# Transformer block: layer norm, causal attention, gated feed-forward, output projection

A Trainium2 kernel in raw Bass, and a series of changes to it. Each change is traced through the code, then its result is given.

The token phase walks eight tiles of 512 tokens: the vector engine normalises, the tensor engine transposes and multiplies, and the query and key results are kept as high and low halves, with Pool forming differences between even and odd key blocks. The attention phase walks the heads two at a time. While one head is multiplied, the next head's row maxima are searched in chunks; a paired chunk takes odd scores plus the `Relu` of even minus odd, reduced by `tensor_tensor_reduce` into `row_max`. The maxima become a shift row for the exponent, and finished tiles are normalised and projected. Raw semaphores order every engine; the search is paced by `diff_ready`, `excess_ready`, `search_ready` and `search_used`.

## The inputs

The reference program's inputs, by name, type and shape:

~~~text
L0_attn_x: float32 [1, 4096, 512]
L0_attn_W_attn: float32 [1536, 512]
L0_attn_W_proj: float32 [512, 512]
L0_attn_w_std: float32 [16]
L0_attn_w_rec: float32 [16]
L0_ffn_gate_w: float32 [512, 1536]
L0_ffn_up_w: float32 [512, 1536]
L0_ffn_down_w: float32 [1536, 512]
L0_ffn_gate_scale: float32 [1536]
L0_ffn_up_scale: float32 [1536]
L0_ffn_down_scale: float32 [512]
~~~

## The kernel

This version passes the check below. Parts that the changes do not touch are left out, as marked.

~~~python
import math
import concourse.bass as bass
from concourse import mybir
from contextlib import ExitStack
F32 = mybir.dt.float32
F16 = mybir.dt.float16
BF16 = mybir.dt.bfloat16
F8 = mybir.dt.float8e4
ALU = mybir.AluOpType
ACT = mybir.ActivationFunctionType
AX = mybir.AxisListType
P = 128
T = 4096
C = 512
H = 16
D = C // H
R = 8
DS = D - R
I = 1536
CC = C // P
IT = I // P
QT = 512
NT = T // QT
TB = QT // P
NB = T // P
ROWS = 3 * D
THRESHOLD = 0.1
EPS = 1e-5
MASKED = -1e30
LIFT = 18 * math.log(2.0) * math.sqrt(D)
EXP_SCALE = 1.0 / math.sqrt(D)
XN_SCALE = 256.0
W_TOP = 4096.0
FUSE_TOP = 32768.0
FP8_SLACK = 1.0625
NQK = 2 * CC
NACC = NQK + 2 * TB
NPRE = 3 * CC
PAIR_PARTS = ((0, 0), (0, 1), (1, 0))
def token_phase(nc, a, keep, scratch):
    with ExitStack() as ctx:
        sem = lambda name: ctx.enter_context(nc.semaphore(name))
        sb = lambda name, shape, dt: ctx.enter_context(nc.sbuf_tensor(name, shape, dt))
# ... lines 44 to 79 left out
        ps = [ctx.enter_context(nc.psum_tensor(f"tok_ps{n}", [P, QT], F32)) for n in range(8)]
# ... lines 81 to 128 left out
        def slab_source(n):
            w, kind, c = slabs[n]
            if kind < 2:
                return w[c * P:(c + 1) * P, :]
            return w[c * 3 * P:(c + 1) * 3 * P, :].rearrange("(i p) n -> p i n", p=P)
        def slab_target(n):
            _, kind, c = slabs[n]
            if kind < 2:
                return gate_up[:, kind, c, :]
            return down[:, 3 * c:3 * c + 3, :].rearrange("p i n -> p (i n)")
        def by_head(flat):
            return flat.rearrange("p (h d) -> p h d", h=H)
# ... lines 141 to 143 left out
            def load_x(t):
                sp.dma_start(keep["x"][:, t * TB:(t + 1) * TB, :],
                             a["x"][t * QT:(t + 1) * QT, :].rearrange("(b p) c -> p b c", p=P))\
                    .then_inc(x_in[t], 16)
# ... lines 148 to 180 left out
        def _(pool):
            for name in ("ident", "ident16", "mask_kq", "mask_qk"):
                nc.gpsimd.memset(keep[name][:, :], 0.0).then_inc(const_zero, 1)
            pool.wait_ge(const_zero, 4)
            for name in ("ident", "ident16"):
# ... lines 186 to 195 left out
            nc.gpsimd.partition_all_reduce(peak[:, 1, 0:3], peak[:, 0, 0:3], P,
                                           bass.bass_isa.ReduceOp.max).then_inc(peak_all, 1)
            def block_differences(t, c, first=False):
                n, m = CC + c, t * CC + c
                even, odd = (qk_part[:, n % 2, :, :].rearrange("p k (j two q) -> p k j two q", two=2, q=P)
# ... lines 201 to 206 left out
                nc.gpsimd.tensor_tensor(wide, even[:, 0, :, :], odd[:, 0, :, :], ALU.subtract)\
                    .then_inc(kd_step, 1)
                pool.wait_ge(kd_step, t * (4 * CC) + (4 * c + 1))
                nc.gpsimd.tensor_tensor(wide, wide, even[:, 1, :, :], ALU.add).then_inc(kd_step, 1)
                pool.wait_ge(kd_step, t * (4 * CC) + (4 * c + 2))
                if c % 2 == 0 and not (first and c == 0):
                    pool.wait_ge(kd_saved, t * 64 + c // 2 * 32)
                nc.gpsimd.tensor_tensor(high, wide, odd[:, 1, :, :], ALU.subtract).then_inc(kd_step, 1)
                pool.wait_ge(kd_step, t * (4 * CC) + (4 * c + 3))
                nc.gpsimd.tensor_tensor(wide, wide, odd[:, 1, :, :], ALU.subtract).then_inc(kd_step, 1)
                pool.wait_ge(kd_step, t * (4 * CC) + (4 * c + 4))
                nc.gpsimd.tensor_tensor(kd_part[:, 1, c % 2, :], kd_wide[:, :], kd_part[:, 0, c % 2, :],
                                        ALU.subtract).then_inc(kd_ready, 1)
# ... lines 220 to 232 left out
        def _(pe):
            def transposes(t, c):
                if c == 0:
                    pe.wait_ge(xn_ready, t * TB + TB)
                if c >= 2:
                    pe.wait_ge(xt_high, t * CC + (c - 1))
                    pe.wait_ge(xt_low, t * CC + (c - 1))
                for b in range(TB):
                    mm = nc.tensor.transpose(turn[c % 2][:, b * P:(b + 1) * P],
                                             xn[:, b, c * P:(c + 1) * P], keep["ident"][:, :])
                mm.then_inc(turned, 1)
            def tile(t, first=False, last=False):
                pe.wait_ge(xt_high, t * CC + CC)
                pe.wait_ge(xt_low, t * CC + CC)
                for n in range(NQK + TB):
# ... lines 248 to 255 left out
                    for c in range(CC):
                        for m, (wp, xp) in enumerate(PAIR_PARTS):
# ... lines 258 to 263 left out
                            else:
                                b = n - NQK
                                mm = nc.tensor.matmul(acc[n % 2][:, :],
                                                      xt_part[:, xp, c, b * P:(b + 1) * P],
                                                      w_v[:, wp, c, :], **edge)
                    mm.then_inc(acc_ready, 1)
                if first:
                    pe.wait_ge(wide_act, CC)
                    pe.wait_ge(wide_pool, CC)
                for i in range(IT):
                    for k in (0, 1):
                        if i >= 2:
                            pe.wait_ge(fuse_ready if k else silu_ready, t * IT + (i - 1))
                        for c in range(CC):
                            for part in (0, 1):
                                mm = nc.tensor.matmul(gu[k][i % 2][:, :],
# ... lines 280 to 282 left out
                                                      stop=(c == CC - 1 and part == 1))
                        mm.then_inc(up_ready if k else gate_ready, 1)
                if first:
                    pe.wait_ge(wide_act, NPRE // 2)
                    pe.wait_ge(wide_pool, NPRE // 2)
                for b in range(TB):
# ... lines 289 to 293 left out
                    for i in range(IT):
# ... lines 295 to 299 left out
                        for part in (0, 1):
                            mm = nc.tensor.matmul(acc[n % 2][:, :],
                                                  fuse_part[:, part, i, b * P:(b + 1) * P],
                                                  down[:, i, :], start=(i == 0 and part == 0),
                                                  stop=(i == IT - 1 and part == 1))
                    mm.then_inc(acc_ready, 1)
                    if not last:
                        for c in ((0, 1), (2,), (3,), ())[b]:
                            transposes(t + 1, c)
            pe.wait_ge(const_done, 5)
            for c in range(CC):
                transposes(0, c)
            tile(0, first=True)
            with pe.Fori(1, NT - 1) as t:
                tile(t)
            tile(NT - 1, last=True)
        @block.scalar
        def _(act):
            def load_slab(n):
                kind = slabs[n][1]
                act.dma_start(stage[:, n % 2, :] if kind < 2
                              else stage[:, n % 2, :].rearrange("p (i n) -> p i n", i=3),
                              slab_source(n)).then_inc(slab_in[n % 2], 16)
            def cast_slab(n):
                act.wait_ge(slab_in[n % 2], 16 * (n // 2 + 1))
                if n >= 3 and n % 2:
                    act.wait_ge(wide_pool, n // 2)
                if n >= 2 and n % 2 == 0:
                    act.wait_ge(wide_act, n // 2)
                nc.scalar.activation(stage8[:, n % 2, :], stage[:, n % 2, :], ACT.Copy, saturate=False)\
                    .then_inc(slab_cast, 1)
                if n % 2 == 0:
                    act.wait_ge(slab_cast, n + 1)
                    nc.scalar.activation(slab_target(n), stage8[:, 0, :], ACT.Copy).then_inc(wide_act, 1)
                if n + 2 < NPRE:
                    act.wait_ge(slab_cast, n + 1)
                    if slabs[n][1] < 2:
                        act.wait_ge(slab_peak, n + 1)
                    load_slab(n + 2)
            def turn_high(t, c):
                act.wait_ge(turned, t * CC + (c + 1))
                nc.scalar.activation(xt_part[:, 0, c, :], turn[c % 2][:, :], ACT.Copy)\
                    .then_inc(xt_high, 1)
            def tile(t, first=False, last=False):
                for n in range(NQK):
                    act.wait_ge(acc_ready, t * NACC + (n + 1))
                    act.wait_ge(qk_saved[n % 2], t * (NQK // 2 * 32) + (n // 2 + 1) * 32)
                    if n >= CC + 2:
                        act.wait_ge(kd_step, t * (4 * CC) + (4 * (n - 2 - CC) + 4))
                    elif n < 2 and not first:
                        act.wait_ge(kd_step, t * (4 * CC) - (4 * (2 - n) - 4))
                    nc.scalar.activation(qk_part[:, n % 2, 0, :], acc[n % 2][:, :], ACT.Copy,
                                         scale=feat[:, 0, n % CC:n % CC + 1]).then_inc(high_ready, 1)
                    if first:
                        cast_slab(n)
                for b in range(TB):
                    act.wait_ge(acc_ready, t * NACC + (NQK + b + 1))
                    act.wait_ge(v_saved[b % 2], t * (TB // 2 * 16) + (b // 2 + 1) * 16)
                    nc.scalar.activation(v_parts[:, b % 2, :, 0, :], by_head(acc[b % 2][:, :]),
                                         ACT.Copy, scale=factor[:, 1:2]).then_inc(high_ready, 1)
                    act.wait_ge(v_left, t * TB + (b + 1))
                    nc.scalar.activation(v_parts[:, b % 2, :, 1, :], by_head(v_rest[:, b % 2, :]),
                                         ACT.Copy).then_inc(v_mid, 1)
                    if first:
                        cast_slab(NQK + b)
                for i in range(IT + 1):
                    if i < IT:
                        act.wait_ge(gate_ready, t * IT + (i + 1))
                        if i >= 2:
                            act.wait_ge(fuse_ready, t * IT + (i - 1))
                        nc.scalar.activation(gate[:, i % 2, :], gu[0][i % 2][:, :], ACT.Silu,
                                             scale=gu_scale[:, 0, i:i + 1]).then_inc(silu_ready, 1)
                    if i >= 1:
                        act.wait_ge(fuse_ready, t * IT + i)
                        nc.scalar.activation(fuse_part[:, 0, i - 1, :], fuse[:, (i - 1) % 2, :],
                                             ACT.Copy).then_inc(fuse_high, 1)
                    if first and i == TB * 2:
                        act.wait_ge(var_ready, 2)
                        nc.scalar.activation(root[:, TB:NB], var_eps[:, TB:NB], ACT.Sqrt)\
                            .then_inc(root_ready, 1)
                if not last:
                    for c in range(CC):
                        turn_high(t + 1, c)
# ... lines 383 to 409 left out
        def _(dve):
            steps = [0]
            def then_step(ins):
                steps[0] += 1
                ins.then_inc(step, 1)
                dve.wait_ge(step, steps[0])
            def refine_root(r, v, tmp):
                then_step(nc.vector.reciprocal(tmp, r))
                then_step(nc.vector.tensor_tensor(tmp, tmp, v, ALU.mult))
                then_step(nc.vector.tensor_tensor(tmp, tmp, r, ALU.add))
                then_step(nc.vector.tensor_scalar(r, tmp, 0.5, None, ALU.mult))
            def tile_stats(t):
                dve.wait_ge(x_in[t], 16)
                for b in range(TB):
                    ins = nc.vector.bn_stats(stats[:, b, :], keep["x"][:, t * TB + b, :])
                then_step(ins)
                for b in range(TB):
                    ins = nc.vector.bn_aggr(moments[:, t * TB + b, :], stats[:, b, :])
                then_step(ins)
            def variances(lo, hi):
                nc.vector.tensor_scalar(var_eps[:, lo:hi], moments[:, lo:hi, 1], EPS, None, ALU.add)\
                    .then_inc(var_ready, 1)
            def inverse_roots(lo, hi):
                r, tmp = root[:, lo:hi], rstd[:, lo:hi]
                refine_root(r, var_eps[:, lo:hi], tmp)
                then_step(nc.vector.reciprocal(tmp, r))
                then_step(nc.vector.tensor_scalar(tmp, tmp, XN_SCALE, None, ALU.mult))
            def normalise(t, b):
                nc.vector.tensor_scalar(xn[:, b, :], keep["x"][:, bass.ds(t * TB + b, 1), :]
                                        .rearrange("p b c -> p (b c)"),
                                        moments[:, bass.ds(t * TB + b, 1), 0],
                                        rstd[:, bass.ds(t * TB + b, 1)],
                                        ALU.subtract, ALU.mult).then_inc(xn_ready, 1)
            def turn_low(t, c):
                dve.wait_ge(xt_high, t * CC + (c + 1))
                nc.vector.tensor_tensor(xt_part[:, 1, c, :], turn[c % 2][:, :], xt_part[:, 0, c, :],
                                        ALU.subtract).then_inc(xt_low, 1)
            def slab_peaks(n):
                dve.wait_ge(slab_in[n % 2], 16 * (n // 2 + 1))
                nc.vector.tensor_reduce(slab_max[:, n:n + 1], stage[:, n % 2, :], AX.X, ALU.max,
                                        apply_absolute_value=True).then_inc(slab_peak, 1)
            def tile(t, first=False, last=False):
                for n in range(NQK):
                    dve.wait_ge(high_ready, t * (NQK + TB) + (n + 1))
# ... lines 454 to 539 left out
            for m in range(3):
                dve.wait_ge(raw_in[m], 16)
                ins = nc.vector.tensor_reduce(peak[:, 0, m:m + 1], raw[:, m, :, :]
                                              .rearrange("p c f -> p (c f)"), AX.X, ALU.max,
                                              apply_absolute_value=True)
            ins.then_inc(peak_ready, 1)
            low = [raw[:, m, :, :].rearrange("p c (h d) -> p c h d", h=H)[:, :, :, DS:D] for m in (0, 1)]
            for k, (m, u) in enumerate(((0, 1), (1, 0), (1, 1), (0, 0))):
# ... lines 548 to 552 left out
            for m in (0, 1):
                for c in range(CC):
                    ins = nc.vector.tensor_tensor(low[m][:, c, :, :], low_t[2 * m][:, c, :, :],
                                                  low_t[2 * m + 1][:, c, :, :], ALU.add)
                ins.then_inc(swapped, 1)
            dve.wait_ge(swapped, 2)
            dve.wait_ge(peak_all, 1)
# ... lines 560 to 572 left out
            for m in range(3):
# ... lines 574 to 580 left out
                if m == 0:
# ... lines 582 to 584 left out
                    refine_root(feat[:, 5:7, :], feat[:, 2:4, :], feat_step[:, :, :])
                    then_step(nc.vector.tensor_scalar(feat[:, 1, :], feat[:, 3, :], THRESHOLD, None,
                                                      ALU.is_gt))
                    then_step(nc.vector.tensor_tensor(feat[:, 7, :], feat[:, 4, :], feat[:, 1, :],
# ... lines 589 to 595 left out
                    then_step(nc.vector.tensor_tensor(feat[:, 5, :], feat[:, 5, :], feat[:, 6, :],
                                                      ALU.add))
                    then_step(nc.vector.tensor_scalar(feat[:, 0, :], feat[:, 5, :], factor[:, 1:2], None,
                                                      ALU.mult))
                    nc.vector.tensor_scalar(gu_scale[:, 0, :], gu_scale[:, 0, :],
                                            1.0 / XN_SCALE, None, ALU.mult).then_inc(factors_ready, 1)
            tile(0, first=True)
            with dve.Fori(1, NT - 1) as t:
                tile(t)
            tile(NT - 1, last=True)
def score_pairs():
    pairs = []
    for i in range(NT):
        for j in range(0, TB * i, 2):
            pairs.append((i, [(j, 0, 0, QT, False), (j + 1, 0, QT, QT, False)]))
        j = TB * i
        pairs.append((i, [(j, 0, 0, QT, True), (j + 1, P, QT, QT - P, True)]))
        pairs.append((i, [(j + 2, 2 * P, 0, QT - 2 * P, True), (j + 3, 3 * P, 2 * P, QT - 3 * P, True)]))
    return pairs
PAIR_WIDTH = 2 * (QT // P)
def max_chunks():
    chunks = []
    for r in range(NB):
        paired = r // 2 * 2
        for j in range(0, paired, PAIR_WIDTH):
            chunks.append(([r], j, min(PAIR_WIDTH, paired - j), True))
        if r % (2 * TB) == 2 * TB - 2:
            chunks.append((list(range(r - 2 * TB + 2, r + 1, 2)), None, 1, False))
        if r % TB == TB - 1:
            chunks.append(([r - 2, r], None, 2, False))
    return chunks
PAIRS = score_pairs()
CHUNKS = max_chunks()
NPAIR = len(PAIRS)
NIT = 2 * NPAIR
NCHUNK = len(CHUNKS)
PAIRED = [c for c in range(NCHUNK) if CHUNKS[c][3]]
NPAIRED = len(PAIRED)
paired_before = lambda c: sum(1 for p in PAIRED if p < c)
MAXIMA = NB // PAIR_WIDTH + 1
FIRST_SLOT = 4
LAST_SLOT = NPAIR - 6
PV_LAG = 2
OUT_LAG = 1
NP_BUF = 4
PACE = 2.3
LOADS = 9 * 16
RING = 3
HALF = H // 2
LAST_IT = HALF - 1
def width_of(n):
    return sum(st[3] for st in PAIRS[n % NPAIR][1])
def chunk_slots():
    blocks_of = lambda chunk: len(chunk[0]) * chunk[2]
    span = [width_of(n) if FIRST_SLOT <= n < LAST_SLOT else 0 for n in range(NPAIR)]
    total, done, slot, slots = sum(blocks_of(c) for c in CHUNKS), 0, FIRST_SLOT, []
    for chunk in CHUNKS:
        while (done + blocks_of(chunk) / 2) * sum(span) >= total * sum(span[:slot + 1]) and slot < LAST_SLOT - 1:
            slot += 1
        slots.append(slot)
        done += blocks_of(chunk)
    return slots
CHUNK_SLOT = chunk_slots()
def chunks_at(slot):
    return [c for c in range(NCHUNK) if CHUNK_SLOT[c] == slot]
def in_last_head(n, last):
    return last and n >= NPAIR
def split_of(n, last=False):
    width = width_of(n)
    if in_last_head(n, last):
        return min(width, 512)
    searched = sum((CHUNKS[c][2] * P // 2 if CHUNKS[c][3] else QT) + 100 for c in chunks_at(n % NPAIR))
    split = int((searched + width) / (1 + PACE)) // 32 * 32
    return width if width - split < 64 else split
def dve_before(n, last=False):
    return sum(1 for m in range(n) if width_of(m) > split_of(m, last))
NDVE = dve_before(NIT)
def tile_end(i):
    return (i + 1) * (i + 2) - 1
def tile_due(i):
    return tile_end(i) + 9 if i >= 0 else 0
def unit_slot(u):
    i, c = divmod(u, CC)
    return tile_due(i - 1) + (c + 1) * (tile_due(i) - tile_due(i - 1)) // CC
NUNIT = NT * CC
units_in = lambda slot: [u for u in range(NUNIT) if unit_slot(u) == slot]
pieces_in = lambda slot: [(i, slot - tile_due(i) - 3) for i in range(NT) if 0 <= slot - tile_due(i) - 3 < TB]
TAIL = tile_due(NT - 1) + 3 + TB + 1
def attention_phase(nc, a, keep, scratch, out):
    with ExitStack() as ctx:
        sem = lambda name: ctx.enter_context(nc.semaphore(name))
        sb = lambda name, shape, dt: ctx.enter_context(nc.sbuf_tensor(name, shape, dt))
        q_sb = [sb(f"q_sb{k}", [P, T], F16) for k in (0, 1)]
        k_sb = [sb(f"k_sb{k}", [P, T], F16) for k in (0, 1)]
        v_sb = [sb(f"v_sb{k}", [P, NB, P], BF16) for k in (0, 1)]
        probs = sb("probs", [P, NP_BUF, 2 * QT], F32)
        probs_low = sb("probs_low", [P, NP_BUF, 2 * QT], F16)
        out_sb = sb("out_sb", [P, 2, QT], F32)
        kd_sb = [sb(f"kd_sb{k}", [P, T // 2], F16) for k in (0, 1)]
        ticket = sb("ticket", [1, 4], F32)
        row_max = sb("row_max", [P, NB, MAXIMA], F32)
        excess = sb("excess", [P, 2, QT], F32)
        head_max = sb("head_max", [P, NB], F32)
        shift = sb("shift", [NB, P], F16)
        w_raw = probs[:, :, :].rearrange("p b q -> p (b q)")[:, 0:CC * C]
        w_proj = sb("w_proj_sb", [P, 2, CC, C], F16)
        w_peak = sb("w_peak", [P, 2], F32)
        w_factor = sb("w_factor", [P, 3], F32)
        parts = sb("parts", [P, RING, 4, QT], F32)
        attn = sb("attn", [P, 2, QT], F32)
        attn_part = sb("attn_part", [P, 2, 2, CC, QT], F16)
        scores = [ctx.enter_context(nc.psum_tensor(f"scores{n}", [P, 2 * QT], F32)) for n in (0, 1)]
        search = [ctx.enter_context(nc.psum_tensor(f"search{n}", [P, QT], F32)) for n in (0, 1)]
        out_ps = [ctx.enter_context(nc.psum_tensor(f"out_ps{n}", [P, QT], F32)) for n in (0, 1)]
        probs_high = probs[:, :, :].rearrange("p b q -> p (b q)").bitcast(BF16)\
            .rearrange("p (b q two) -> p b q two", b=NP_BUF, two=2)
        filled = sem("filled")
        qk_loaded = [sem("qk_loaded0"), sem("qk_loaded1")]
        v_loaded = [sem("v_loaded0"), sem("v_loaded1")]
        shift_loaded = [sem("shift_loaded0"), sem("shift_loaded1")]
        scores_ready = sem("scores_ready")
# ... lines 717 to 727 left out
        max_turned = sem("max_turned")
        shift_ready = sem("shift_ready")
        w_in = sem("w_in")
        peak_ready = sem("peak_ready")
        peak_all = sem("peak_all")
        w_step = sem("w_step")
        w_high = sem("w_high")
        w_split = sem("w_split")
        parts_in = [sem(f"parts_in{k}") for k in range(RING)]
        parts_added = sem("parts_added")
        out_step = sem("out_step")
        attn_ready = sem("attn_ready")
        attn_high = sem("attn_high")
        attn_low = sem("attn_low")
        proj_ready = sem("proj_ready")
        y_ready = sem("y_ready")
        y_saved = sem("y_saved")
        block = ctx.enter_context(nc.Block())
        def banks_of(base, c):
            if base is first and c % 2 == 1:
                return scores[0][:, 0:QT], scores[0][:, QT:2 * QT]
            return search[0], search[1]
        def pe_search_diff(pe, base, b, c):
            (r,), j, blocks, _ = CHUNKS[c]
            if c == 0:
                pe.wait_ge(qk_loaded[b], base["loads"][b])
                if base is not first:
                    pe.wait_ge(shift_ready, base["head"])
            if base is not first:
                pe.wait_ge(excess_ready, base["paired"] + paired_before(c))
            elif paired_before(c - 1) > 0:
                pe.wait_ge(excess_ready, paired_before(c - 1))
            width = blocks * P // 2
            nc.tensor.matmul(banks_of(base, c)[0][:, 0:width], q_sb[b][0:ROWS, r * P:(r + 1) * P],
                             kd_sb[b][0:ROWS, j * P // 2:j * P // 2 + width], start=True, stop=True)\
                .then_inc(diff_ready, 1)
        def pe_search(pe, base, b, c):
            rows, j, blocks, paired = CHUNKS[c]
            bank = banks_of(base, c)[1]
            if base is not first:
                pe.wait_ge(search_used, base["chunk"] + c)
            elif c >= 2:
                pe.wait_ge(search_used, c - 1)
            if paired:
                (r,), width = rows, blocks * P // 2
                odd = k_sb[b][0:ROWS, j * P:(j + blocks) * P]\
                    .rearrange("p (j two q) -> p j two q", two=2, q=P)[:, :, 1, :]
                mm = nc.tensor.matmul(bank[:, 0:width].rearrange("p (j q) -> p j q", q=P),
                                      q_sb[b][0:ROWS, r * P:(r + 1) * P], odd, start=True, stop=True)
            else:
                width = blocks * P
                for x, r in enumerate(rows):
                    nc.tensor.matmul(bank[:, x * width:(x + 1) * width], q_sb[b][0:ROWS, r * P:(r + 1) * P],
                                     k_sb[b][0:ROWS, (r + 1) * P - width:(r + 1) * P], start=True, stop=False)
                    mm = nc.tensor.matmul(bank[:, (x + 1) * width - P:(x + 1) * width], keep["ident16"][:, :],
                                          keep["mask_qk"][:, :], start=False, stop=True)
            mm.then_inc(search_ready, 1)
        def act_search(act, base, c):
            width, n = CHUNKS[c][2] * P // 2, paired_before(c)
            act.wait_ge(diff_ready, base["paired"] + (n + 1))
            if n >= 2:
                act.wait_ge(search_used, base["chunk"] + (PAIRED[n - 2] + 1))
            elif base is not first:
                act.wait_ge(search_used, base["chunk"] - (NCHUNK - PAIRED[n - 2] - 1))
            nc.scalar.activation(excess[:, n % 2, 0:width], banks_of(base, c)[0][:, 0:width], ACT.Relu)\
                .then_inc(excess_ready, 1)
        def dve_search(dve, base, c):
            rows, j, blocks, paired = CHUNKS[c]
            bank = banks_of(base, c)[1]
            dve.wait_ge(search_ready, base["chunk"] + (c + 1))
            if paired:
                width, n = blocks * P // 2, paired_before(c)
                dve.wait_ge(excess_ready, base["paired"] + (n + 1))
                nc.vector.memset(ticket[:, n % 4:n % 4 + 1], 0.0)
                ins = nc.vector.tensor_tensor_reduce(excess[:, n % 2, 0:width], excess[:, n % 2, 0:width],
                                                     bank[:, 0:width], 1.0, MASKED, ALU.add, ALU.max,
                                                     row_max[:, rows[0], j // PAIR_WIDTH:j // PAIR_WIDTH + 1])
            else:
                ins = nc.vector.reduce_max(row_max[:, rows[0]:rows[-1] + 1:2, MAXIMA - 1],
                                           bank[:, :].rearrange("p (r q) -> p r q", q=blocks * P), AX.X)
            ins.then_inc(search_used, 1)
        def dve_max(dve, base):
            dve.wait_ge(search_used, base["chunk"] + NCHUNK)
            nc.vector.reduce_max(head_max[:, :], row_max[:, :, :], AX.X).then_inc(max_ready, 1)
        def pe_turn(pe, base):
            pe.wait_ge(max_ready, base["head"] + 1)
            nc.tensor.transpose(search[0][0:NB, 0:P], head_max[:, :], keep["ident"][:, :])\
                .then_inc(max_turned, 1)
        def dve_shift(dve, base, b):
            dve.wait_ge(max_turned, base["head"] + 1)
            dve.wait_ge(shift_loaded[1 - b], base["shifts"][1 - b])
            nc.vector.tensor_scalar(shift[:, :], search[0][0:NB, 0:P], -1.0, LIFT, ALU.mult, ALU.add)\
                .then_inc(shift_ready, 1)
        def sp_shift(sp, base, b):
            sp.wait_ge(shift_ready, base["head"] + 1)
            sp.dma_start(q_sb[b][ROWS:ROWS + 1, :],
                         shift[:, :]).then_inc(shift_loaded[b], 16)
        def sp_load(sp, head, b):
            rows = bass.ds(head * D, D)
            for at, part in ((0, 0), (1, 0), (2, 1)):
                sp.dma_start(q_sb[b][at * D:(at + 1) * D, :], scratch["qk"][0, part, rows, :])\
                    .then_inc(qk_loaded[b], 16)
            for at, part in ((0, 0), (1, 1), (2, 0)):
                sp.dma_start(k_sb[b][at * D:(at + 1) * D, :], scratch["qk"][1, part, rows, :])\
                    .then_inc(qk_loaded[b], 16)
                sp.dma_start(kd_sb[b][at * D:(at + 1) * D, :], scratch["kd"][part, rows, :])\
                    .then_inc(qk_loaded[b], 16)
        def sp_load_v(sp, head, b):
            sp.dma_start(v_sb[b][:, :, :], scratch["v"].rearrange("(n p) h m -> p n h m", p=P)
                         [:, :, bass.ds(head, 1), :].rearrange("p n h m -> p n (h m)"))\
                .then_inc(v_loaded[b], 16)
        def search_base(it, s):
            b = 1 - s
            return {"chunk": it * (2 * NCHUNK) + (s + 1) * NCHUNK,
                    "paired": (it * 2 + (s + 1)) * NPAIRED, "head": it * 2 + (s + 1),
                    "loads": {b: it * LOADS + (1 if s == 0 else 2) * LOADS},
                    "shifts": {s: it * 16 + 16}}
        first = {"chunk": 0, "paired": 0, "head": 0, "loads": {0: LOADS}, "shifts": {1: 0}}
        @block.gpsimd
        def _(pool):
            for b in (0, 1):
                nc.gpsimd.memset(k_sb[b][ROWS:ROWS + 1, :], 1.0).then_inc(filled, 1)
                pool.wait_ge(filled, b + 1)
            nc.gpsimd.memset(row_max[:, :, :], MASKED).then_inc(filled, 1)
            pool.wait_ge(peak_ready, 1)
            nc.gpsimd.partition_all_reduce(w_peak[:, 1:2], w_peak[:, 0:1], P,
                                           bass.bass_isa.ReduceOp.max).then_inc(peak_all, 1)
            def low_part(it, n, last=False):
                pool.wait_ge(exp_done, it * NIT + (n + 1))
                pool.wait_ge(pv_done, it * NIT + (n + 1))
                width = split_of(n, last)
                nc.gpsimd.tensor_tensor(probs_low[:, n % NP_BUF, 0:width], probs[:, n % NP_BUF, 0:width],
                                        probs_high[:, n % NP_BUF, 0:width, 1], ALU.subtract)\
                    .then_inc(low_pool, 1)
# ... lines 862 to 874 left out
        def _(pe):
            pe.sem_inc(pv_done, NP_BUF)
            pe.wait_ge(filled, 3)
            for c in range(NCHUNK):
                if CHUNKS[c][3]:
# ... lines 880 to 882 left out
            def score_pair(it, n):
# ... lines 884 to 890 left out
                for j, q0, col, width, diag in steps:
# ... lines 892 to 895 left out
                    if diag:
                        mm = nc.tensor.matmul(out[:, 0:P], keep["ident16"][:, :],
                                              keep["mask_kq"][:, :], start=False, stop=True)
                mm.then_inc(scores_ready, 1)
            def product_step(it, n, x, last=False):
                head, k = divmod(n, NPAIR)
                s = head % 2
# ... lines 903 to 919 left out
                if x == len(steps) - 1:
                    mm.then_inc(pv_done, 1)
            def slot(it, n, last=False):
                if n + 1 < NIT or not last:
                    score_pair(it, n + 1)
# ... lines 925 to 944 left out
            for n in range(NPAIR, NPAIR + TAIL):
# ... lines 946 to 950 left out
                for i, b in pieces_in(n - NPAIR):
# ... lines 952 to 958 left out
                    for c in range(CC):
                        for p, (ap, wp) in enumerate(PAIR_PARTS):
                            mm = nc.tensor.matmul(search[m % 2][:, :],
                                                  attn_part[:, i % 2, ap, c, b * P:(b + 1) * P],
                                                  w_proj[:, wp, c, :], start=(c == 0 and p == 0),
                                                  stop=(c == CC - 1 and p == 2))
                    mm.then_inc(proj_ready, 1)
        @block.vector
        def _(dve):
# ... lines 968 to 978 left out
            nc.vector.scalar_tensor_tensor(out=w_proj[:, 1, :, :].rearrange("p c f -> p (c f)"),
                                           in0=w_raw, scalar=w_factor[:, 0:1],
                                           in1=w_proj[:, 0, :, :].rearrange("p c f -> p (c f)"),
                                           op0=ALU.mult, op1=ALU.subtract).then_inc(w_split, 1)
            dve.wait_ge(filled, 3)
            for c in range(NCHUNK):
                dve_search(dve, first, c)
            dve_max(dve, first)
            dve.wait_ge(max_turned, 1)
            nc.vector.tensor_scalar(shift[:, :], search[0][0:NB, 0:P], -1.0, LIFT, ALU.mult, ALU.add)\
                .then_inc(shift_ready, 1)
            def slot(it, n, last=False):
                head, k = divmod(n, NPAIR)
                base = None if last and head == 1 else search_base(it, head)
# ... lines 993 to 1020 left out
            def normalised_low(u):
                i, c = divmod(u, CC)
                dve.wait_ge(attn_high, u + 1)
                nc.vector.tensor_tensor(attn_part[:, i % 2, 1, c, :], attn[:, u % 2, :],
                                        attn_part[:, i % 2, 0, c, :], ALU.subtract)\
                    .then_inc(attn_low, 1)
# ... lines 1027 to 1045 left out
        def _(act):
            act.sem_inc(out_copied, 2)
            def exp_pair(it, n):
                act.wait_ge(scores_ready, it * NIT + (n + 1))
                act.wait_ge(pv_done, it * NIT + (n + 1))
                nc.scalar.activation(probs[:, n % NP_BUF, 0:width_of(n)], scores[n % 2][:, 0:width_of(n)],
                                     ACT.Exp, scale=EXP_SCALE).then_inc(exp_done, 1)
            def copy_output(it, n):
                head, k = divmod(n, NPAIR)
                i = PAIRS[k][0]
                if k < NPAIR - 1 and PAIRS[k + 1][0] == i:
                    return
                tile = head * NT + i
                act.wait_ge(pv_done, it * NIT + (n + 1 + NP_BUF))
                act.wait_ge(out_saved[tile % 2], it * (NT * 16) + (tile // 2 + 1) * 16)
                nc.scalar.activation(out_sb[:, tile % 2, :], out_ps[tile % 2][:, :], ACT.Copy)\
                    .then_inc(out_copied, 1)
# ... lines 1063 to 1070 left out
            LAG = PV_LAG + OUT_LAG
            for n in range(LAG):
                exp_pair(0, n)
            def slot(it, n):
                for at, lo, hi in ((n - 1, 1, None), (n, 0, 1)):
                    head, k = divmod(at, NPAIR)
                    for c in ([c for c in chunks_at(k) if CHUNKS[c][3]][lo:hi] if head < 2 else []):
                        act_search(act, {"chunk": it * (2 * NCHUNK) + (head + 1) * NCHUNK,
                                         "paired": (it * 2 + (head + 1)) * NPAIRED}, c)
                    if at == n - 1:
                        copy_output(it, n - LAG)
# ... lines 1082 to 1101 left out
        def _(sp):
# ... lines 1103 to 1108 left out
            def store_output(it, s, i):
                tile = s * NT + i
                sp.wait_ge(out_copied, it * (2 * NT) + (tile + 1 + 2))
                sp.dma_start(scratch["out"][:, bass.ds(it * (2 * D) + s * D, D), i * QT:(i + 1) * QT],
                             out_sb[:, tile % 2, :]).then_inc(out_saved[tile % 2], 16)
            def head(it, s, load):
                for i in range(NT):
                    if i == NT - 1:
                        sp_shift(sp, search_base(it, s), 1 - s)
                        if load:
                            sp.wait_ge(scores_ready, it * NIT + (s + 1) * NPAIR)
                            sp_load(sp, it * 2 + (s + 2), s)
                    store_output(it, s, i)
                if load:
                    sp.wait_ge(pv_done, it * NIT + ((s + 1) * NPAIR + NP_BUF))
                    sp_load_v(sp, it * 2 + (s + 2), s)
            def store_y(i):
                sp.wait_ge(y_ready, (i + 1) * TB)
                sp.dma_start(out[i * QT:(i + 1) * QT, :].rearrange("(b p) c -> p b c", p=P),
                             keep["x"][:, i * TB:(i + 1) * TB, :]).then_inc(y_saved, 16)
            with sp.Fori(0, LAST_IT) as it:
                for s in (0, 1):
# ... lines 1131 to 1151 left out
def build(nc, a, out):
    scratch = {
        "qk": nc.dram_tensor("qk_scratch", (2, 2, C, T), F16).ap(),
        "kd": nc.dram_tensor("kd_scratch", (2, C, T // 2), F16).ap(),
        "v": nc.dram_tensor("v_scratch", (T, H, P), BF16).ap(),
        "out": nc.dram_tensor("out_scratch", (4, C, T), F32).ap(),
    }
    with ExitStack() as ctx:
        sb = lambda c, name, shape, dt: c.enter_context(nc.sbuf_tensor(name, shape, dt))
# ... lines 1161 to 1170 left out
def kernel(**inputs):
# ... lines 1172 to 1198 left out
    args = {n: nc.dram_tensor(f"in_{n}", v.shape, _mybir.dt.from_np(v.dtype), kind="ExternalInput").ap()
            for n, v in data.items()}
    out = nc.dram_tensor("out", (T, C), F32, kind="ExternalOutput").ap()
# ... lines 1202 to 1205 left out
~~~

## The check

Each version is built for the chip and then run in the instruction-level simulator with its race detector on. The run must end, and the outputs must be finite and agree with the reference within bounds. A version can fail by a data race (a PSUM bank conflict among them), a semaphore race, a deadlock, NaN or inf, wrong values, a read of memory that it has not written, or a refusal by the build. The simulator fills memory that was never written with NaN and refuses most reads of bytes that still belong to an earlier tile.

## Change 1, to the kernel above

~~~diff
--- before.py
+++ after.py
@@ -618,11 +618,8 @@
     for r in range(NB):
         paired = r // 2 * 2
         for j in range(0, paired, PAIR_WIDTH):
-            chunks.append(([r], j, min(PAIR_WIDTH, paired - j), True))
-        if r % (2 * TB) == 2 * TB - 2:
-            chunks.append((list(range(r - 2 * TB + 2, r + 1, 2)), None, 1, False))
-        if r % TB == TB - 1:
-            chunks.append(([r - 2, r], None, 2, False))
+            chunks.append((r, j, min(PAIR_WIDTH, paired - j), True))
+        chunks.append((r, paired, r + 1 - paired, False))
     return chunks
 PAIRS = score_pairs()
 CHUNKS = max_chunks()
@@ -646,14 +643,13 @@
 def width_of(n):
     return sum(st[3] for st in PAIRS[n % NPAIR][1])
 def chunk_slots():
-    blocks_of = lambda chunk: len(chunk[0]) * chunk[2]
     span = [width_of(n) if FIRST_SLOT <= n < LAST_SLOT else 0 for n in range(NPAIR)]
-    total, done, slot, slots = sum(blocks_of(c) for c in CHUNKS), 0, FIRST_SLOT, []
-    for chunk in CHUNKS:
-        while (done + blocks_of(chunk) / 2) * sum(span) >= total * sum(span[:slot + 1]) and slot < LAST_SLOT - 1:
+    total, done, slot, slots = sum(width for _, _, width, _ in CHUNKS), 0, FIRST_SLOT, []
+    for _, _, width, _ in CHUNKS:
+        while (done + width / 2) * sum(span) >= total * sum(span[:slot + 1]) and slot < LAST_SLOT - 1:
             slot += 1
         slots.append(slot)
-        done += blocks_of(chunk)
+        done += width
     return slots
 CHUNK_SLOT = chunk_slots()
 def chunks_at(slot):
@@ -664,7 +660,7 @@
     width = width_of(n)
     if in_last_head(n, last):
         return min(width, 512)
-    searched = sum((CHUNKS[c][2] * P // 2 if CHUNKS[c][3] else QT) + 100 for c in chunks_at(n % NPAIR))
+    searched = sum((CHUNKS[c][2] * P // (2 if CHUNKS[c][3] else 1)) + 100 for c in chunks_at(n % NPAIR))
     split = int((searched + width) / (1 + PACE)) // 32 * 32
     return width if width - split < 64 else split
 def dve_before(n, last=False):
@@ -692,7 +688,7 @@
         probs_low = sb("probs_low", [P, NP_BUF, 2 * QT], F16)
         out_sb = sb("out_sb", [P, 2, QT], F32)
         kd_sb = [sb(f"kd_sb{k}", [P, T // 2], F16) for k in (0, 1)]
-        ticket = sb("ticket", [1, 4], F32)
+        ticket = sb("ticket", [1, 1], F32)
         row_max = sb("row_max", [P, NB, MAXIMA], F32)
         excess = sb("excess", [P, 2, QT], F32)
         head_max = sb("head_max", [P, NB], F32)
@@ -748,11 +744,7 @@
                 return scores[0][:, 0:QT], scores[0][:, QT:2 * QT]
             return search[0], search[1]
         def pe_search_diff(pe, base, b, c):
-            (r,), j, blocks, _ = CHUNKS[c]
-            if c == 0:
-                pe.wait_ge(qk_loaded[b], base["loads"][b])
-                if base is not first:
-                    pe.wait_ge(shift_ready, base["head"])
+            r, j, blocks, _ = CHUNKS[c]
             if base is not first:
                 pe.wait_ge(excess_ready, base["paired"] + paired_before(c))
             elif paired_before(c - 1) > 0:
@@ -762,25 +754,28 @@
                              kd_sb[b][0:ROWS, j * P // 2:j * P // 2 + width], start=True, stop=True)\
                 .then_inc(diff_ready, 1)
         def pe_search(pe, base, b, c):
-            rows, j, blocks, paired = CHUNKS[c]
+            r, j, blocks, paired = CHUNKS[c]
             bank = banks_of(base, c)[1]
+            if c == 0:
+                pe.wait_ge(qk_loaded[b], base["loads"][b])
+                if base is not first:
+                    pe.wait_ge(shift_ready, base["head"])
             if base is not first:
                 pe.wait_ge(search_used, base["chunk"] + c)
             elif c >= 2:
                 pe.wait_ge(search_used, c - 1)
+            keys = k_sb[b][0:ROWS, j * P:(j + blocks) * P]
             if paired:
-                (r,), width = rows, blocks * P // 2
-                odd = k_sb[b][0:ROWS, j * P:(j + blocks) * P]\
-                    .rearrange("p (j two q) -> p j two q", two=2, q=P)[:, :, 1, :]
-                mm = nc.tensor.matmul(bank[:, 0:width].rearrange("p (j q) -> p j q", q=P),
-                                      q_sb[b][0:ROWS, r * P:(r + 1) * P], odd, start=True, stop=True)
+                keys = keys.rearrange("p (j two q) -> p j two q", two=2, q=P)[:, :, 1, :]
+                width = blocks * P // 2
+                out = bank[:, 0:width].rearrange("p (j q) -> p j q", q=P)
             else:
                 width = blocks * P
-                for x, r in enumerate(rows):
-                    nc.tensor.matmul(bank[:, x * width:(x + 1) * width], q_sb[b][0:ROWS, r * P:(r + 1) * P],
-                                     k_sb[b][0:ROWS, (r + 1) * P - width:(r + 1) * P], start=True, stop=False)
-                    mm = nc.tensor.matmul(bank[:, (x + 1) * width - P:(x + 1) * width], keep["ident16"][:, :],
-                                          keep["mask_qk"][:, :], start=False, stop=True)
+                out = bank[:, 0:width]
+            mm = nc.tensor.matmul(out, q_sb[b][0:ROWS, r * P:(r + 1) * P], keys, start=True, stop=paired)
+            if not paired:
+                mm = nc.tensor.matmul(bank[:, width - P:width], keep["ident16"][:, :],
+                                      keep["mask_qk"][:, :], start=False, stop=True)
             mm.then_inc(search_ready, 1)
         def act_search(act, base, c):
             width, n = CHUNKS[c][2] * P // 2, paired_before(c)
@@ -792,19 +787,18 @@
             nc.scalar.activation(excess[:, n % 2, 0:width], banks_of(base, c)[0][:, 0:width], ACT.Relu)\
                 .then_inc(excess_ready, 1)
         def dve_search(dve, base, c):
-            rows, j, blocks, paired = CHUNKS[c]
+            r, j, blocks, paired = CHUNKS[c]
             bank = banks_of(base, c)[1]
             dve.wait_ge(search_ready, base["chunk"] + (c + 1))
             if paired:
                 width, n = blocks * P // 2, paired_before(c)
                 dve.wait_ge(excess_ready, base["paired"] + (n + 1))
-                nc.vector.memset(ticket[:, n % 4:n % 4 + 1], 0.0)
+                nc.vector.memset(ticket[:, :], 0.0)
                 ins = nc.vector.tensor_tensor_reduce(excess[:, n % 2, 0:width], excess[:, n % 2, 0:width],
                                                      bank[:, 0:width], 1.0, MASKED, ALU.add, ALU.max,
-                                                     row_max[:, rows[0], j // PAIR_WIDTH:j // PAIR_WIDTH + 1])
+                                                     row_max[:, r, j // PAIR_WIDTH:j // PAIR_WIDTH + 1])
             else:
-                ins = nc.vector.reduce_max(row_max[:, rows[0]:rows[-1] + 1:2, MAXIMA - 1],
-                                           bank[:, :].rearrange("p (r q) -> p r q", q=blocks * P), AX.X)
+                ins = nc.vector.reduce_max(row_max[:, r, MAXIMA - 1:MAXIMA], bank[:, 0:blocks * P], AX.X)
             ins.then_inc(search_used, 1)
         def dve_max(dve, base):
             dve.wait_ge(search_used, base["chunk"] + NCHUNK)
~~~

The change gives each row block its own unpaired search chunk, moves the chunk-zero waits from `pe_search_diff` into `pe_search`, and shrinks `ticket` to one element. Two things are to be checked: whether the waits in `pe_search` precede every read of `q_sb`, `k_sb` and `kd_sb` by a head's search, and whether successive `memset` writes of `ticket` are ordered by a semaphore in the `first` search.

`CHUNKS[0]` is now `(0, 0, 1, False)` and the first paired entry is `CHUNKS[2]`. In the `first` search, `for c in range(NCHUNK):` ascends, so `pe_search` for chunk 0 awaits `qk_loaded[0]` at `LOADS`, 144 for nine DMAs of 16, before any paired chunk reads `kd_sb`. The loads are ordered there.

Every paired `dve_search` clears the single element of `ticket`. The memset has no increment, so the first count that shows it done is the `search_used` of the reduction behind it. Row blocks 2 to 9 alternate paired and unpaired chunks. Row block 10 has `paired` equal to 10 and gives adjacent paired chunks 18 and 19, with `n` 8 and 9.

Chunk 19 awaits `search_ready` at 20, whose `pe_search` awaited `search_used` at `c - 1`, 18, covering chunks 0 to 17. Its `excess_ready` wait rests on `PAIRED[7] + 1`, 17. Neither covers chunk 18's memset, so the two writes race by the detector's rule. Both store 0.0, so a chip would keep the same value.

Verdict: it fails with a data race.

Result: the version failed with a data race.

~~~text
RaceCondition: Single-core race (core 0)
WRITE(ticket) without proper synchronization with prior op WRITE(ticket) which is DVE instruction #634, but this WRITE is only synchronized with DVE instructions through #633.
Prior Instruction I-10407 : DVE Memset wait:S[excess_ready]>=9 out=[dt.float32@ticket_set:[[1, 1], [1, 1]]] mode=Const constant=0 
Current Instruction I-10411 : DVE Memset wait:S[excess_ready]>=10 out=[dt.float32@ticket_set:[[1, 1], [1, 1]]] mode=Const constant=0 
~~~

## Change 2, to the kernel above

This one passes the check and is taken as given; later changes start from it.

~~~diff
--- before.py
+++ after.py
@@ -618,11 +618,8 @@
     for r in range(NB):
         paired = r // 2 * 2
         for j in range(0, paired, PAIR_WIDTH):
-            chunks.append(([r], j, min(PAIR_WIDTH, paired - j), True))
-        if r % (2 * TB) == 2 * TB - 2:
-            chunks.append((list(range(r - 2 * TB + 2, r + 1, 2)), None, 1, False))
-        if r % TB == TB - 1:
-            chunks.append(([r - 2, r], None, 2, False))
+            chunks.append((r, j, min(PAIR_WIDTH, paired - j), True))
+        chunks.append((r, paired, r + 1 - paired, False))
     return chunks
 PAIRS = score_pairs()
 CHUNKS = max_chunks()
@@ -646,14 +643,13 @@
 def width_of(n):
     return sum(st[3] for st in PAIRS[n % NPAIR][1])
 def chunk_slots():
-    blocks_of = lambda chunk: len(chunk[0]) * chunk[2]
     span = [width_of(n) if FIRST_SLOT <= n < LAST_SLOT else 0 for n in range(NPAIR)]
-    total, done, slot, slots = sum(blocks_of(c) for c in CHUNKS), 0, FIRST_SLOT, []
-    for chunk in CHUNKS:
-        while (done + blocks_of(chunk) / 2) * sum(span) >= total * sum(span[:slot + 1]) and slot < LAST_SLOT - 1:
+    total, done, slot, slots = sum(width for _, _, width, _ in CHUNKS), 0, FIRST_SLOT, []
+    for _, _, width, _ in CHUNKS:
+        while (done + width / 2) * sum(span) >= total * sum(span[:slot + 1]) and slot < LAST_SLOT - 1:
             slot += 1
         slots.append(slot)
-        done += blocks_of(chunk)
+        done += width
     return slots
 CHUNK_SLOT = chunk_slots()
 def chunks_at(slot):
@@ -664,7 +660,7 @@
     width = width_of(n)
     if in_last_head(n, last):
         return min(width, 512)
-    searched = sum((CHUNKS[c][2] * P // 2 if CHUNKS[c][3] else QT) + 100 for c in chunks_at(n % NPAIR))
+    searched = sum((CHUNKS[c][2] * P // (2 if CHUNKS[c][3] else 1)) + 100 for c in chunks_at(n % NPAIR))
     split = int((searched + width) / (1 + PACE)) // 32 * 32
     return width if width - split < 64 else split
 def dve_before(n, last=False):
@@ -748,11 +744,7 @@
                 return scores[0][:, 0:QT], scores[0][:, QT:2 * QT]
             return search[0], search[1]
         def pe_search_diff(pe, base, b, c):
-            (r,), j, blocks, _ = CHUNKS[c]
-            if c == 0:
-                pe.wait_ge(qk_loaded[b], base["loads"][b])
-                if base is not first:
-                    pe.wait_ge(shift_ready, base["head"])
+            r, j, blocks, _ = CHUNKS[c]
             if base is not first:
                 pe.wait_ge(excess_ready, base["paired"] + paired_before(c))
             elif paired_before(c - 1) > 0:
@@ -762,25 +754,28 @@
                              kd_sb[b][0:ROWS, j * P // 2:j * P // 2 + width], start=True, stop=True)\
                 .then_inc(diff_ready, 1)
         def pe_search(pe, base, b, c):
-            rows, j, blocks, paired = CHUNKS[c]
+            r, j, blocks, paired = CHUNKS[c]
             bank = banks_of(base, c)[1]
+            if c == 0:
+                pe.wait_ge(qk_loaded[b], base["loads"][b])
+                if base is not first:
+                    pe.wait_ge(shift_ready, base["head"])
             if base is not first:
                 pe.wait_ge(search_used, base["chunk"] + c)
             elif c >= 2:
                 pe.wait_ge(search_used, c - 1)
+            keys = k_sb[b][0:ROWS, j * P:(j + blocks) * P]
             if paired:
-                (r,), width = rows, blocks * P // 2
-                odd = k_sb[b][0:ROWS, j * P:(j + blocks) * P]\
-                    .rearrange("p (j two q) -> p j two q", two=2, q=P)[:, :, 1, :]
-                mm = nc.tensor.matmul(bank[:, 0:width].rearrange("p (j q) -> p j q", q=P),
-                                      q_sb[b][0:ROWS, r * P:(r + 1) * P], odd, start=True, stop=True)
+                keys = keys.rearrange("p (j two q) -> p j two q", two=2, q=P)[:, :, 1, :]
+                width = blocks * P // 2
+                out = bank[:, 0:width].rearrange("p (j q) -> p j q", q=P)
             else:
                 width = blocks * P
-                for x, r in enumerate(rows):
-                    nc.tensor.matmul(bank[:, x * width:(x + 1) * width], q_sb[b][0:ROWS, r * P:(r + 1) * P],
-                                     k_sb[b][0:ROWS, (r + 1) * P - width:(r + 1) * P], start=True, stop=False)
-                    mm = nc.tensor.matmul(bank[:, (x + 1) * width - P:(x + 1) * width], keep["ident16"][:, :],
-                                          keep["mask_qk"][:, :], start=False, stop=True)
+                out = bank[:, 0:width]
+            mm = nc.tensor.matmul(out, q_sb[b][0:ROWS, r * P:(r + 1) * P], keys, start=True, stop=paired)
+            if not paired:
+                mm = nc.tensor.matmul(bank[:, width - P:width], keep["ident16"][:, :],
+                                      keep["mask_qk"][:, :], start=False, stop=True)
             mm.then_inc(search_ready, 1)
         def act_search(act, base, c):
             width, n = CHUNKS[c][2] * P // 2, paired_before(c)
@@ -792,19 +787,18 @@
             nc.scalar.activation(excess[:, n % 2, 0:width], banks_of(base, c)[0][:, 0:width], ACT.Relu)\
                 .then_inc(excess_ready, 1)
         def dve_search(dve, base, c):
-            rows, j, blocks, paired = CHUNKS[c]
+            r, j, blocks, paired = CHUNKS[c]
             bank = banks_of(base, c)[1]
             dve.wait_ge(search_ready, base["chunk"] + (c + 1))
             if paired:
                 width, n = blocks * P // 2, paired_before(c)
                 dve.wait_ge(excess_ready, base["paired"] + (n + 1))
-                nc.vector.memset(ticket[:, n % 4:n % 4 + 1], 0.0)
+                dve.wait_ge(filled, 3)
                 ins = nc.vector.tensor_tensor_reduce(excess[:, n % 2, 0:width], excess[:, n % 2, 0:width],
                                                      bank[:, 0:width], 1.0, MASKED, ALU.add, ALU.max,
-                                                     row_max[:, rows[0], j // PAIR_WIDTH:j // PAIR_WIDTH + 1])
+                                                     row_max[:, r, j // PAIR_WIDTH:j // PAIR_WIDTH + 1])
             else:
-                ins = nc.vector.reduce_max(row_max[:, rows[0]:rows[-1] + 1:2, MAXIMA - 1],
-                                           bank[:, :].rearrange("p (r q) -> p r q", q=blocks * P), AX.X)
+                ins = nc.vector.reduce_max(row_max[:, r, MAXIMA - 1:MAXIMA], bank[:, 0:blocks * P], AX.X)
             ins.then_inc(search_used, 1)
         def dve_max(dve, base):
             dve.wait_ge(search_used, base["chunk"] + NCHUNK)
~~~

## Change 3, on top of change 2

~~~diff
--- before.py
+++ after.py
@@ -793,7 +793,7 @@
             if paired:
                 width, n = blocks * P // 2, paired_before(c)
                 dve.wait_ge(excess_ready, base["paired"] + (n + 1))
-                dve.wait_ge(filled, 3)
+                nc.vector.memset(ticket[:, :], 0.0)
                 ins = nc.vector.tensor_tensor_reduce(excess[:, n % 2, 0:width], excess[:, n % 2, 0:width],
                                                      bank[:, 0:width], 1.0, MASKED, ALU.add, ALU.max,
                                                      row_max[:, r, j // PAIR_WIDTH:j // PAIR_WIDTH + 1])
~~~

The change replaces the wait on `filled` inside `dve_search` by a memset of all of `ticket` before each paired reduction. Two things are to be checked: whether the Pool memset of `row_max` is still ordered before the first `tensor_tensor_reduce` writes it, and whether the `ticket` memsets of consecutive paired chunks are ordered by a semaphore in the `first` search.

Pool increments `filled` twice for row `ROWS` of `k_sb` and a third time for `nc.gpsimd.memset(row_max[:, :, :], MASKED)`. The vector engine still executes `dve.wait_ge(filled, 3)` ahead of its loop over `dve_search(dve, first, c)`. The fill of `row_max` therefore precedes the first reduction that writes it.

The memset covers all four elements of `ticket`, so each paired chunk writes the same 16 bytes, and it carries no increment. Row blocks 0 and 1 give chunks 0 and 1, blocks 2 to 9 give chunks 2 to 17, paired and unpaired in turn, and block 10 gives paired chunks 18 and 19.

In `first`, `pe_search` awaits `search_used` at `c - 1`, which proves chunks through `c - 2`. In the alternating stretch that is the previous paired chunk. For chunk 19 it is unpaired chunk 17, and `act_search` adds only `PAIRED[7] + 1`, which is 17. No awaited count proves chunk 18's memset done, so the two writes race under the detector. Both store 0.0, so a chip would be unharmed.

Verdict: it fails with a data race.

Result: the version failed with a data race.

~~~text
RaceCondition: Single-core race (core 0)
WRITE(ticket) without proper synchronization with prior op WRITE(ticket) which is DVE instruction #634, but this WRITE is only synchronized with DVE instructions through #633.
Prior Instruction I-10407 : DVE Memset wait:S[excess_ready]>=9 out=[dt.float32@ticket_set:[[4, 1], [1, 4]]] mode=Const constant=0 
Current Instruction I-10411 : DVE Memset wait:S[excess_ready]>=10 out=[dt.float32@ticket_set:[[4, 1], [1, 4]]] mode=Const constant=0 
~~~

## Change 4, on top of change 2

~~~diff
--- before.py
+++ after.py
@@ -660,7 +660,7 @@
     width = width_of(n)
     if in_last_head(n, last):
         return min(width, 512)
-    searched = sum((CHUNKS[c][2] * P // (2 if CHUNKS[c][3] else 1)) + 100 for c in chunks_at(n % NPAIR))
+    searched = sum((CHUNKS[c][2] * P // 2 if CHUNKS[c][3] else QT) + 100 for c in chunks_at(n % NPAIR))
     split = int((searched + width) / (1 + PACE)) // 32 * 32
     return width if width - split < 64 else split
 def dve_before(n, last=False):
@@ -793,7 +793,7 @@
             if paired:
                 width, n = blocks * P // 2, paired_before(c)
                 dve.wait_ge(excess_ready, base["paired"] + (n + 1))
-                dve.wait_ge(filled, 3)
+                nc.vector.memset(ticket[:, n % 4:n % 4 + 1], 0.0)
                 ins = nc.vector.tensor_tensor_reduce(excess[:, n % 2, 0:width], excess[:, n % 2, 0:width],
                                                      bank[:, 0:width], 1.0, MASKED, ALU.add, ALU.max,
                                                      row_max[:, r, j // PAIR_WIDTH:j // PAIR_WIDTH + 1])
~~~

The change replaces the wait on `filled` in `dve_search` by a memset of one of four `ticket` elements, and counts every unpaired chunk as `QT` columns in `split_of`. Two things are to be checked: whether a `ticket` element's earlier memset is known complete before its reuse four paired chunks later, and whether all engines' widths and counts follow the new `split_of`.

The memset writes element `n % 4`, so paired chunks `n` and `n - 4` share four bytes. Before it, `dve_search` awaits `excess_ready` at `n + 1`, and `act_search` raised that only after `search_used` reached `PAIRED[n - 2] + 1`. `search_used` rises once per chunk from one vector queue, which the Trainium skill's page "PSUM — Partial Sum Buffer" calls strict FIFO, so chunk `n - 2` and everything earlier is done. For later heads, `pe_search` awaits `base["chunk"] + c`, every preceding chunk. Reuse at distance four is ordered. `dve.wait_ge(filled, 3)` still stands ahead of the `first` loop.

`split_of` is evaluated while the kernel is traced; `low_part` takes its width from it, and `dve_before` and `NDVE` compare `width_of` with it. Slot 4 holds chunks 0 to 4: `searched` is 2292, the quotient rounds to 960, and the last line caps it at the pair's 896. Outside the last head Pool takes all 896 columns, and `dve_before` counts no vector share for that pair. Widths and counts move together and stay within the buffer.

Verdict: it passes the check.

Result: the version passed the check.
